# A change to a kernel

A Trainium2 kernel in Tile for eight cores. Each change is traced through the code before it is run; then its result is given, and at the end why.

## The inputs

From the reference program:

~~~python
kernel_name = 'mk_decoder_preln_d1_seqx_r8_0d26a7'
~~~

The reference program's inputs, by name, type and shape, before any split over the cores:

~~~text
x: bfloat16 [4, 256, 256]
ctx_1024: bfloat16 [4, 256, 128]
L0_attn_q_w: bfloat16 [256, 256]
L0_attn_q_b: bfloat16 [256]
L0_attn_k_w: bfloat16 [256, 256]
L0_attn_k_b: bfloat16 [256]
L0_attn_v_w: bfloat16 [256, 256]
L0_attn_v_b: bfloat16 [256]
L0_attn_o_w: bfloat16 [256, 256]
L0_attn_o_b: bfloat16 [256]
L0_xattn_Wq: bfloat16 [128, 128]
L0_xattn_bq: bfloat16 [128]
L0_xattn_Wk: bfloat16 [128, 128]
L0_xattn_bk: bfloat16 [128]
L0_ffn_W1: bfloat16 [1024, 256]
L0_ffn_W2: bfloat16 [256, 1024]
L0_ffn_W3: bfloat16 [1024, 256]
~~~

## The kernel

This version passes the check below.

~~~python
import ml_dtypes
import numpy as np
import concourse.bass as bass
from concourse import mybir
BF = mybir.dt.bfloat16
F32 = mybir.dt.float32
ALU = mybir.AluOpType
ACT = mybir.ActivationFunctionType
AX = mybir.AxisListType
ENG = mybir.EngineType
CORES = ("core_a", "core_b", "hbm")
def input_shard_spec():
    return {
        "x": (("core_a", "core_b"), None, None),
        "ctx_1024": (("core_a", "core_b"), None, None),
        "L0_ffn_W1": (CORES, None),
        "L0_ffn_W3": (CORES, None),
        "L0_ffn_W2": (CORES, None),
    }
def _hadamard(n):
    h = np.ones((1, 1), np.float32)
    while h.shape[0] < n:
        h = np.block([[h, h], [h, -h]])
    return h
def _signs():
    h8 = _hadamard(8)
    s = np.zeros((32, 4, 2, 8, 32), np.float32)
    for d in range(32):
        for jj in range(4):
            for jl in range(2):
                s[d, jj, jl, :, d] = h8[:, 2 * jj + jl]
    return s.reshape(128, 512)
def kernel(tc, ins, outs):
    nc = tc.nc
    out = outs[0]
    bf = ml_dtypes.bfloat16
    c1_np = np.concatenate([np.eye(128), np.kron(np.eye(8), np.ones((16, 16)))], axis=1).astype(bf)
    c2_np = np.concatenate([_hadamard(128) / 32.0, _signs()], axis=1).astype(bf)
    c3_np = np.zeros((128, 2, 257), np.float32)
    for m in range(2):
        c3_np[:, m, m * 128 : (m + 1) * 128] = np.eye(128)
    c3_np[:, :, 0:256] -= 1.0 / 256
    c3_np[:, :, 256] = 1.0 / 256
    c1_dram = nc.inline_tensor(c1_np, name="c1")
    c2_dram = nc.inline_tensor(c2_np, name="c2")
    c3_dram = nc.inline_tensor(c3_np.astype(bf), name="c3")
    V, S, T, G = nc.vector, nc.scalar, nc.tensor, nc.gpsimd
    def row(ap):
        return ap.rearrange("(a d) -> a d", a=1)
    with (
        tc.sbuf_pool(name="sb", bufs=1) as sb,
        tc.psum_pool(name="pm", bufs=4) as p_m,
        tc.psum_pool(name="pw", bufs=2) as p_w,
        tc.psum_pool(name="pe", bufs=1) as p_e,
        tc.psum_pool(name="pf", bufs=1) as p_f,
        tc.manual_schedule(engines={ENG.PE, ENG.Activation, ENG.DVE, ENG.Pool}),
    ):
        def ps(pool, shape, dtype=F32):
            return pool.tile(shape, dtype, name="bank", tag="bank")
        def tile(name, shape, dtype=BF):
            return sb.tile(shape, dtype, name=name)
        w13a = tile("w13a", [128, 8, 2, 2, 128])
        w2a = tile("w2a", [128, 8, 256])
        every = tile("every", [128, 8, 256])
        xb = tile("xb", [128, 2, 256])
        wkT = tile("wkT", [128, 2, 256])
        wvT = tile("wvT", [128, 2, 256])
        wqT = tile("wqT", [128, 2, 256])
        won = tile("won", [128, 2, 256])
        c1 = tile("c1s", [128, 256])
        c2 = tile("c2s", [128, 640])
        cx = tile("cx", [128, 2, 128])
        wxq = tile("wxq", [128, 128])
        wxk = tile("wxk", [128, 128])
        cI = tile("cI", [128, 2, 257])
        w13s = tile("w13s", [128, 2, 2, 128])
        w2n = tile("w2n", [128, 256])
        def wrows(ap):
            return ap.rearrange("(c p) i -> p c i", p=128)
        SP = nc.sync
        half = T.snap(T.partition_id() % 2)
        SP.dma_start(out=xb[:], in_=ins["x"][0].rearrange("(h p) d -> p h d", p=128))
        S.dma_start(out=c1[:], in_=c1_dram[:, :])
        SP.dma_start(out=cx[:], in_=ins["ctx_1024"][0].rearrange("(h p) c -> p h c", p=128))
        SP.dma_start_transpose(out=wkT[:], in_=ins["L0_attn_k_w"][:, :])
        SP.dma_start_transpose(out=wqT[:], in_=ins["L0_attn_q_w"][:, :])
        SP.dma_start_transpose(out=wvT[:], in_=ins["L0_attn_v_w"][:, :])
        SP.dma_start_transpose(out=w13s[:, 0], in_=ins["L0_ffn_W1"][:, :])
        SP.dma_start_transpose(out=w13s[:, 1], in_=ins["L0_ffn_W3"][:, :])
        ident, mask = c1[:, 0:128], c1[:, 128:256]
        had, sgn = c2[:, 0:128], c2[:, 128:640].rearrange("p (l f) -> p l f", l=2)
        S.preload_act_table_set("natural_log_exp_and_others")
        S.dma_start(out=won[:], in_=wrows(ins["L0_attn_o_w"]))
        dum = tile("dum", [128, 256])
        kb = tile("kb", [128, 256])
        vb = tile("vb", [128, 256])
        qb = tile("qb", [128, 256])
        ob = tile("ob", [128, 256])
        obcol = tile("obcol", [128, 2])
        nmean = tile("nmean", [128, 257])
        bq = tile("bq", [128, 1])
        ones2 = tile("ones2", [128, 128])
        sd = tile("sd", [128, 2, 128])
        sdT = tile("sdT", [128, 2, 128])
        onec = tile("onec", [128, 1])
        vext = tile("vext", [128, 2, 2, 129])
        for z in (dum, kb, qb, vb, ob):
            V.memset(z[:], 0.0)
            if z is kb or z is qb:
                V.memset(z[0:2, :], 1.0)
        V.memset(ones2[:], 0.0)
        V.memset(ones2[0:2, :], 1.0)
        V.memset(sd[:], 0.0)
        V.memset(nmean[:, 0:256], -1.0 / 256)
        V.memset(nmean[:, 256:257], 1.0 / 256)
        V.memset(onec[:], 1.0 / 256)
        V.memset(vext[:, :, :, 128:129], 1.0)
        G.dma_start(out=wxq[:], in_=ins["L0_xattn_Wq"][:, :])
        G.dma_start(out=wxk[:], in_=ins["L0_xattn_Wk"][:, :])
        G.dma_start(out=kb[0:1, :], in_=row(ins["L0_attn_k_b"]))
        G.dma_start(out=bq[:], in_=ins["L0_xattn_bq"].rearrange("(d a) -> d a", a=1))
        G.dma_start(out=ob[0:1, :], in_=row(ins["L0_attn_o_b"]))
        G.dma_start(out=qb[0:1, :], in_=row(ins["L0_attn_q_b"]))
        G.dma_start(out=obcol[:], in_=ins["L0_attn_o_b"].rearrange("(j d) -> d j", d=128))
        G.dma_start(out=vb[0:1, :], in_=row(ins["L0_attn_v_b"]))
        G.dma_start(out=w2n[:], in_=ins["L0_ffn_W2"].rearrange("d (j f) -> (d j) f", j=4))
        G.dma_start(out=c2[:], in_=c2_dram[:, :])
        G.dma_start(out=cI[:], in_=c3_dram[:, :, :])
        pdum = ps(p_f, [128, 256])
        def warm(n):
            for _ in range(n):
                T.matmul(pdum[:], dum[:, 0:128], dum[:], start=True, stop=True)
        warm(10)
        st = tile("st", [128, 2, 6], F32)
        mv = tile("mv", [128, 2, 2], F32)
        lnv = tile("lnv", [128, 2], F32)
        rs = tile("rs", [128, 2], F32)
        xc = tile("xc", [128, 2, 256])
        xr = tile("xr", [128, 2, 256])
        xcT = tile("xcT", [128, 2, 2, 128])
        dg = tile("dg", [128, 2, 128])
        ctxT = tile("ctxT", [128, 256])
        mm_ = tile("mm", [128, 128])
        u_ = tile("u", [128, 1], F32)
        rT = tile("rT", [128, 256])
        woT = tile("woT", [128, 2, 256])
        woTc = tile("woTc", [128, 2, 257])
        def t_weight(pool, src):
            p_ = ps(pool, [128, 2, 256], BF)
            for c in range(2):
                for j in range(2):
                    T.transpose(p_[:, c, j * 128 : (j + 1) * 128], src[:, j, c * 128 : (c + 1) * 128], ident)
            return p_
        for h in range(2):
            V.bn_stats(out=st[:, h, :], in_=xb[:, h, :])
        for h in range(2):
            V.bn_aggr(out=mv[:, h, :], in_=st[:, h, :])
            V.tensor_scalar(out=xc[:, h, :], in0=xb[:, h, :], scalar1=mv[:, h, 0:1], scalar2=None, op0=ALU.subtract)
        pxT = [None, None]
        def t_x(h):
            pxT[h] = ps(p_m, [128, 2, 128], BF)
            for c in range(2):
                T.transpose(pxT[h][:, c, :], xc[:, h, c * 128 : (c + 1) * 128], ident)
            V.tensor_copy(out=xcT[:, h], in_=pxT[h][:])
        G.tensor_tensor(out=xr[:], in0=xb[:], in1=xc[:], op=ALU.subtract)
        S.activation(out=lnv[:], in_=mv[:, :, 1], func=ACT.Ln, bias=1e-5)
        S.activation(out=sd[:, :, 0:2], in_=lnv[:].unsqueeze(2).to_broadcast([128, 2, 2]), func=ACT.Exp, scale=0.5)
        S.activation(out=rs[:], in_=lnv[:], func=ACT.Exp, scale=-0.5)
        t_x(0)
        t_x(1)
        pcx = ps(p_w, [128, 256], BF)
        for h in range(2):
            T.transpose(pcx[:, h * 128 : (h + 1) * 128], cx[:, h, :], ident)
        S.copy(out=ctxT[:], in_=pcx[:])
        psd = ps(p_w, [128, 2, 128], BF)
        for h in range(2):
            T.transpose(psd[:, h, :], sd[:, h, :], ident)
        V.tensor_copy(out=sdT[:], in_=psd[:])
        nrs = tile("nrs", [128, 2], F32)
        V.tensor_scalar(out=nrs[:], in0=rs[:], scalar1=-1.0, scalar2=None, op0=ALU.mult)
        for h in range(2):
            V.tensor_scalar(out=dg[:, h, :], in0=ident, scalar1=rs[:, h : h + 1], scalar2=None, op0=ALU.mult)
        kp = tile("kp", [128, 2, 256])
        ek = tile("ek", [128, 2, 256], F32)
        xqT = tile("xqT", [128, 2, 128])
        qp = tile("qp", [128, 2, 128])
        eq = tile("eq", [128, 2, 128], F32)
        pkv = []
        def k_mm(h):
            p_ = ps(p_m, [128, 256])
            pkv.append(p_)
            for c in range(2):
                T.matmul(p_[:], xcT[:, h, c, :], wkT[:, c, :], start=(c == 0), stop=False)
            if h == 0:
                k_mm_bias(0)
        def k_mm_bias(h):
            T.matmul(pkv[h][:], sdT[:, h, :], kb[:], start=False, stop=True)
        def v_mm(pool, h):
            p_ = ps(pool, [128, 256])
            for c in range(2):
                T.matmul(p_[:], xcT[:, h, c, :], wvT[:, c, :], start=(c == 0), stop=False)
            T.matmul(p_[:], sdT[:, h, :], vb[:], start=False, stop=True)
            return p_
        def k_relu(h):
            S.activation(out=ek[:, h, :], in_=pkv[h][:], func=ACT.Relu, scale=nrs[:, h : h + 1], bias=1.0)
        def k_exp(h):
            S.activation(out=ek[:, h, :], in_=ek[:, h, :], func=ACT.Exp, scale=-1.0)
        def k_max(h):
            V.scalar_tensor_tensor(out=kp[:, h, :], in0=pkv[h][:], scalar=rs[:, h : h + 1], in1=ek[:, h, :], op0=ALU.mult, op1=ALU.max)
        def v_out(h, p_):
            S.activation(
                out=vext[:, h, :, 0:128], in_=p_[:].rearrange("p (c e) -> p c e", c=2), func=ACT.Copy, scale=rs[:, h : h + 1]
            )
        xcf, dgf = xc[:].rearrange("p h d -> p (h d)"), dg[:].rearrange("p h t -> p (h t)")
        mx = tile("mx", [128, 2], F32)
        sm = tile("sm", [128, 2], F32)
        pr = tile("pr", [128, 2, 256])
        dgs = tile("dgs", [128, 2, 257])
        aT = tile("aT", [128, 2, 257])
        wos = tile("wos", [128, 2], F32)
        def e_exp(m):
            S.activation(out=pr[:, m, :], in_=pen[:, m, :], func=ACT.Exp, bias=mx[:, m : m + 1], accum_out=sm[:, m : m + 1])
        def e_diag(m):
            V.reciprocal(out=sm[:, m : m + 1], in_=sm[:, m : m + 1])
            V.tensor_scalar(out=dgs[:, m, :], in0=cI[:, m, :], scalar1=sm[:, m : m + 1], scalar2=None, op0=ALU.mult)
        k_mm(0)
        k_relu(0)
        pM = ps(p_e, [128, 129])
        T.matmul(pM[:, 0:128], wxq[:], wxk[:], start=True, stop=True)
        T.matmul(pM[:, 128:129], wxk[:], bq[:], start=True, stop=True)
        S.copy(out=mm_[:], in_=pM[:, 0:128])
        k_mm(1)
        pxq = ps(p_w, [128, 2, 128])
        for c in range(2):
            T.matmul(pxq[:, c, :], xcf[:, bass.ds(half * 256 + c * 128, 128)], dgf[:, bass.ds(half * 128, 128)], start=True, stop=True)
        k_mm_bias(1)
        V.tensor_copy(out=xqT[:], in_=pxq[:])
        pwo = t_weight(p_w, won)
        V.tensor_copy(out=woT[:], in_=pwo[:])
        V.tensor_copy(out=u_[:], in_=pM[:, 128:129])
        k_relu(1)
        k_exp(0)
        pR = ps(p_w, [128, 258])
        T.matmul(pR[:, 0:256], mm_[:], ctxT[:], start=True, stop=True)
        for c in range(2):
            for j in range(2):
                T.matmul(pR[:, 256 + c : 257 + c], won[:, j, c * 128 : (c + 1) * 128], onec[:], start=(j == 0), stop=(j == 1))
        k_exp(1)
        V.tensor_copy(out=wos[:], in_=pR[:, 256:258])
        V.tensor_copy(out=woTc[:, :, 256], in_=pR[:, 256:258])
        V.tensor_scalar(out=rT[:], in0=pR[:, 0:256], scalar1=u_[:], scalar2=None, op0=ALU.add)
        for c in range(2):
            G.tensor_scalar(out=woTc[:, c, 0:256], in0=woT[:, c, :], scalar1=wos[:, c : c + 1], scalar2=None, op0=ALU.subtract)
        cc_ctx = tc.collective(
            replica_groups=[list(range(8))], shared_outs=[w13a[:], w2a[:], every[:]], sems=6
        )
        cc = cc_ctx.__enter__()
        inc13 = cc.remote_dma_broadcast_einops(
            w13a[:].rearrange("p r w c h -> p r (w c h)"), w13s[:].rearrange("p w c h -> p (w c h)"),
            remote_sem=cc.sems[0], repeat="R p f -> S p R f",
        )
        k_max(0)
        pq = ps(p_m, [128, 2, 128])
        for j in range(2):
            T.matmul(pq[:, j, :], qb[:, j * 128 : (j + 1) * 128], ones2[:], start=True, stop=False)
            for c in range(2):
                T.matmul(pq[:, j, :], wqT[:, c, j * 128 : (j + 1) * 128], xqT[:, c, :], start=False, stop=(c == 1))
        S.activation(out=eq[:], in_=pq[:], func=ACT.Relu, scale=-1.0, bias=1.0)
        pv0 = v_mm(p_m, 0)
        v_out(0, pv0)
        pv1 = v_mm(p_w, 1)
        v_out(1, pv1)
        pen = ps(p_e, [128, 2, 256])
        for m in range(2):
            T.matmul(pen[:, m, :], rT[:, m * 128 : (m + 1) * 128], ctxT[:], start=True, stop=True)
        w2u = tile("w2u", [128, 256])
        w2s = tile("w2s", [128, 256])
        pu = ps(p_w, [128, 256])
        for l in range(2):
            T.matmul(pu[:], w2n[:, l * 128 : (l + 1) * 128], sgn[:, l, :], start=(l == 0), stop=(l == 1))
        S.activation(out=eq[:], in_=eq[:], func=ACT.Exp, scale=-1.0)
        S.copy(out=w2u[:], in_=pu[:])
        k_max(1)
        V.tensor_reduce(out=mx[:], in_=pen[:], axis=AX.X, op=ALU.max, negate=True)
        e_exp(0)
        e_exp(1)
        kvbd = tile("kvbd", [128, 2, 128])
        kz = tile("kz", [128, 2, 128])
        an = tile("an", [128, 2, 128])
        ksum = tile("ksum", [128, 2], F32)
        rz = tile("rz", [128, 2, 128], F32)
        pk = ps(p_m, [128, 2, 129])
        for c in range(2):
            for h in range(2):
                T.matmul(pk[:, c, :], kp[:, h, c * 128 : (c + 1) * 128], vext[:, h, c, :], start=(h == 0), stop=(h == 1))
        V.tensor_copy(out=ksum[:], in_=pk[:, :, 128])
        V.tensor_tensor(out=qp[:], in0=eq[:], in1=pq[:], op=ALU.max)
        for c in range(2):
            V.tensor_scalar(out=kz[:, c, :], in0=mask, scalar1=ksum[:, c : c + 1], scalar2=None, op0=ALU.mult)
        V.tensor_tensor(out=kvbd[:], in0=pk[:, :, 0:128], in1=mask.unsqueeze(1).to_broadcast([128, 2, 128]), op=ALU.mult)
        p1 = ps(p_m, [128, 257])
        for c in range(2):
            T.matmul(p1[:], obcol[:, c : c + 1].to_broadcast([128, 128]), nmean[:], start=(c == 0), stop=False)
        T.matmul(p1[:, 0:256], ident, xcf[:, bass.ds(half * 256, 256)], start=False, stop=False)
        T.matmul(p1[:, 0:256], ones2[:], ob[:], start=False, stop=False)
        pz = ps(p_m, [128, 2, 128])
        for c in range(2):
            T.matmul(pz[:, c, :], kz[:, c, :], qp[:, c, :], start=True, stop=True)
        p1T = ps(p_m, [128, 2, 128])
        for j in range(2):
            T.matmul(p1T[:, j, :], xcf[:, bass.ds(half * 256 + j * 128, 128)], ident, start=(j == 0), stop=False)
            T.matmul(p1T[:, j, :], ob[:, j * 128 : (j + 1) * 128], ones2[:], start=False, stop=False)
            for c in range(2):
                T.matmul(p1T[:, j, :], nmean[:, 0:128], obcol[:, c : c + 1].to_broadcast([128, 128]), start=False, stop=False)
        pa = ps(p_m, [128, 2, 128])
        for c in range(2):
            T.matmul(pa[:, c, :], kvbd[:, c, :], qp[:, c, :], start=True, stop=True)
        pv2 = ps(p_w, [128, 256])
        T.matmul(pv2[:], had, w2u[:], start=True, stop=True)
        S.activation(out=rz[:], in_=pz[:], func=ACT.Ln, bias=1e-6)
        S.activation(out=rz[:], in_=rz[:], func=ACT.Exp, scale=-1.0)
        S.copy(out=w2s[:], in_=pv2[:])
        inc2 = cc.remote_dma_broadcast_einops(w2a[:], w2s[:], remote_sem=cc.sems[1], repeat="R p f -> S p R f")
        e_diag(0)
        e_diag(1)
        pat = []
        for n in range(2):
            pat.append(ps((p_e, p_w)[n], [128, 257]))
            for m in range(2):
                T.matmul(pat[n][:], pr[:, m, n * 128 : (n + 1) * 128], dgs[:, m, :], start=(m == 0), stop=(m == 1))
        V.tensor_tensor(out=an[:], in0=pa[:], in1=rz[:], op=ALU.mult)
        for c in range(2):
            T.matmul(p1[:], an[:, c, :], woTc[:, c, :], start=False, stop=(c == 1))
        for j in range(2):
            for c in range(2):
                T.matmul(p1T[:, j, :], woTc[:, c, j * 128 : (j + 1) * 128], an[:, c, :], start=False, stop=(j == 1 and c == 1))
        x1T = tile("x1T", [128, 2, 128])
        x1 = tile("x1", [128, 257], F32)
        st2 = tile("st2", [128, 6], F32)
        mv2 = tile("mv2", [128, 2], F32)
        rs2 = tile("rs2", [128, 1], F32)
        m2 = tile("m2", [128, 1], F32)
        S.copy(out=aT[:, 0, :], in_=pat[0][:])
        V.tensor_copy(out=aT[:, 1, :], in_=pat[1][:])
        V.bn_stats(out=st2[:], in_=p1[:, 0:256])
        S.copy(out=x1T[:], in_=p1T[:])
        V.bn_aggr(out=mv2[:], in_=st2[:])
        S.activation(out=rs2[:], in_=mv2[:, 1:2], func=ACT.Ln, bias=1e-5)
        S.activation(out=rs2[:], in_=rs2[:], func=ACT.Exp, scale=-0.5)
        V.tensor_copy(out=x1[:], in_=p1[:])
        p_x = ps(p_w, [128, 256])
        T.matmul(p_x[:], ident, xr[:].rearrange("p h d -> p (h d)")[:, bass.ds(half * 256, 256)], start=True, stop=True)
        py = ps(p_m, [128, 257])
        for c in range(2):
            T.matmul(py[:], x1T[:, c, :], aT[:, c, :], start=(c == 0), stop=(c == 1))
        x2 = tile("x2", [128, 256])
        x2r = tile("x2r", [128, 256], F32)
        V.scalar_tensor_tensor(out=x2[:], in0=py[:, 0:256], scalar=rs2[:], in1=x1[:, 0:256], op0=ALU.mult, op1=ALU.add)
        st3 = tile("st3", [128, 6], F32)
        mv3 = tile("mv3", [128, 2], F32)
        rs3 = tile("rs3", [128, 1], F32)
        rs3b = tile("rs3b", [128, 1])
        x2T = tile("x2T", [128, 2, 128])
        x3T = tile("x3T", [128, 2, 128])
        warm(4)
        p3 = ps(p_e, [128, 2, 128], BF)
        for c in range(2):
            T.transpose(p3[:, c, :], x2[:, c * 128 : (c + 1) * 128], ident)
        S.copy(out=x2T[:], in_=p3[:])
        V.bn_stats(out=st3[:], in_=x2[:])
        V.bn_aggr(out=mv3[:], in_=st3[:])
        S.activation(out=rs3[:], in_=mv3[:, 1:2], func=ACT.Ln, bias=1e-5)
        S.activation(out=rs3b[:], in_=rs3[:], func=ACT.Exp, scale=-0.5)
        S.preload_act_table_set("silu_and_others")
        V.scalar_tensor_tensor(out=m2[:], in0=py[:, 256:257], scalar=rs2[:], in1=x1[:, 256:257], op0=ALU.mult, op1=ALU.add)
        V.scalar_tensor_tensor(out=x2r[:], in0=p_x[:], scalar=m2[:], in1=x2[:], op0=ALU.add, op1=ALU.add)
        cc.wait_inc(cc.sems[0], inc13, acquire=[w13a[:]])
        cc.wait_inc(cc.sems[1], inc2, acquire=[w2a[:]])
        gs = tile("gs", [128, 8, 128])
        hT = tile("hT", [128, 8, 128])
        def up(dst, w, j, src):
            for c in range(2):
                T.matmul(dst, w13a[:, j, w, c, :], src[:, c, :], start=(c == 0), stop=(c == 1))
        pl = [ps(p_w, [128, 4, 128]) for _ in range(2)]
        for j in range(3):
            up(pl[j // 4][:, j % 4, :], 1, j, x2T)
        prs = ps(p_e, [128, 128])
        T.matmul(prs[:], rs3b[:].to_broadcast([128, 128]), ident, start=True, stop=True)
        V.tensor_tensor(out=x3T[:], in0=x2T[:], in1=prs[:].unsqueeze(1).to_broadcast([128, 2, 128]), op=ALU.mult)
        V.tensor_copy(out=rs3[:], in_=rs3b[:])
        for j in range(3, 8):
            up(pl[j // 4][:, j % 4, :], 1, j, x2T)
        ls = tile("ls", [128, 6, 128])
        V.tensor_copy(out=ls[:, 0:4, :], in_=pl[0][:])
        V.tensor_copy(out=ls[:, 4:6, :], in_=pl[1][:, 0:2, :])
        pf = ps(p_f, [128, 256])
        def down(j):
            T.matmul(
                pf[:].rearrange("p (r d) -> p r d", r=8), hT[:, j, :], w2a[:, :, j * 32 : (j + 1) * 32],
                start=(j == 0), stop=(j == 7),
            )
        for b, n in ((0, 2), (2, 2), (4, 2), (6, 1), (7, 1)):
            pg = ps(p_m if b < 7 else p_e, [128, n, 128])
            for i in range(n):
                up(pg[:, i, :], 0, b + i, x3T)
            S.activation(out=gs[:, b : b + n, :], in_=pg[:], func=ACT.Silu)
            V.tensor_tensor(
                out=hT[:, b : b + n, :], in0=ls[:, b : b + n, :] if b < 6 else pl[1][:, b - 4 : b - 4 + n, :],
                in1=gs[:, b : b + n, :], op=ALU.mult,
            )
        for j in range(8):
            down(j)
        xf = tile("xf", [128, 256])
        V.scalar_tensor_tensor(out=xf[:], in0=pf[:], scalar=rs3[:], in1=x2r[:], op0=ALU.mult, op1=ALU.add)
        pieces = [slice(0, 16), slice(16, 53), slice(53, 90), slice(90, 128)]
        incs = [
            cc.remote_dma_broadcast_einops(every[p], xf[p], remote_sem=cc.sems[2 + k], repeat="R p f -> S p R f")
            for k, p in enumerate(pieces)
        ]
        for k, p in enumerate(pieces):
            cc.wait_inc(cc.sems[2 + k], incs[k], acquire=[every[p]])
        cc_ctx.__exit__(None, None, None)
        for k, p in enumerate(pieces):
            SP.dma_start(out=out.rearrange("b (h p) d -> p (b h) d", p=128)[p], in_=every[p])
~~~

## The check

Each version is built for the chip and then run in the instruction-level simulator with its race detector on. The run must end, and the outputs must be finite and agree with the reference within bounds. A version can fail by a data race, a semaphore race, a deadlock, NaN or inf, wrong values, a read of memory that it has not written, or a refusal by the build. The simulator fills memory that was never written with NaN and refuses most reads of bytes that still belong to an earlier tile. Tile gives a tile its slot at its first write; tiles of one tag take their slots in the order in which the code first writes them, while other ready work may be reordered; a deadlock over slots is found when the kernel is built.

## Change 1, to the kernel above

~~~diff
--- before.py
+++ after.py
@@ -75,22 +75,20 @@
         cI = tile("cI", [128, 2, 257])
         w13s = tile("w13s", [128, 2, 2, 128])
         w2n = tile("w2n", [128, 256])
-        def wrows(ap):
-            return ap.rearrange("(c p) i -> p c i", p=128)
         SP = nc.sync
         half = T.snap(T.partition_id() % 2)
         SP.dma_start(out=xb[:], in_=ins["x"][0].rearrange("(h p) d -> p h d", p=128))
         S.dma_start(out=c1[:], in_=c1_dram[:, :])
         SP.dma_start(out=cx[:], in_=ins["ctx_1024"][0].rearrange("(h p) c -> p h c", p=128))
         SP.dma_start_transpose(out=wkT[:], in_=ins["L0_attn_k_w"][:, :])
+        SP.dma_start_transpose(out=wvT[:], in_=ins["L0_attn_v_w"][:, :])
         SP.dma_start_transpose(out=wqT[:], in_=ins["L0_attn_q_w"][:, :])
-        SP.dma_start_transpose(out=wvT[:], in_=ins["L0_attn_v_w"][:, :])
         SP.dma_start_transpose(out=w13s[:, 0], in_=ins["L0_ffn_W1"][:, :])
         SP.dma_start_transpose(out=w13s[:, 1], in_=ins["L0_ffn_W3"][:, :])
         ident, mask = c1[:, 0:128], c1[:, 128:256]
         had, sgn = c2[:, 0:128], c2[:, 128:640].rearrange("p (l f) -> p l f", l=2)
         S.preload_act_table_set("natural_log_exp_and_others")
-        S.dma_start(out=won[:], in_=wrows(ins["L0_attn_o_w"]))
+        S.dma_start(out=won[:], in_=ins["L0_attn_o_w"].rearrange("(c p) i -> p c i", p=128))
         dum = tile("dum", [128, 256])
         kb = tile("kb", [128, 256])
         vb = tile("vb", [128, 256])
@@ -100,32 +98,27 @@
         nmean = tile("nmean", [128, 257])
         bq = tile("bq", [128, 1])
         ones2 = tile("ones2", [128, 128])
-        sd = tile("sd", [128, 2, 128])
-        sdT = tile("sdT", [128, 2, 128])
-        onec = tile("onec", [128, 1])
         vext = tile("vext", [128, 2, 2, 129])
-        for z in (dum, kb, qb, vb, ob):
+        for z in (dum, kb, vb, qb, ob):
             V.memset(z[:], 0.0)
             if z is kb or z is qb:
                 V.memset(z[0:2, :], 1.0)
         V.memset(ones2[:], 0.0)
         V.memset(ones2[0:2, :], 1.0)
-        V.memset(sd[:], 0.0)
         V.memset(nmean[:, 0:256], -1.0 / 256)
         V.memset(nmean[:, 256:257], 1.0 / 256)
-        V.memset(onec[:], 1.0 / 256)
         V.memset(vext[:, :, :, 128:129], 1.0)
         G.dma_start(out=wxq[:], in_=ins["L0_xattn_Wq"][:, :])
         G.dma_start(out=wxk[:], in_=ins["L0_xattn_Wk"][:, :])
+        G.dma_start(out=bq[:], in_=ins["L0_xattn_bq"].rearrange("(d a) -> d a", a=1))
         G.dma_start(out=kb[0:1, :], in_=row(ins["L0_attn_k_b"]))
-        G.dma_start(out=bq[:], in_=ins["L0_xattn_bq"].rearrange("(d a) -> d a", a=1))
+        G.dma_start(out=vb[0:1, :], in_=row(ins["L0_attn_v_b"]))
+        G.dma_start(out=qb[0:1, :], in_=row(ins["L0_attn_q_b"]))
+        G.dma_start(out=cI[:], in_=c3_dram[:, :, :])
         G.dma_start(out=ob[0:1, :], in_=row(ins["L0_attn_o_b"]))
-        G.dma_start(out=qb[0:1, :], in_=row(ins["L0_attn_q_b"]))
         G.dma_start(out=obcol[:], in_=ins["L0_attn_o_b"].rearrange("(j d) -> d j", d=128))
-        G.dma_start(out=vb[0:1, :], in_=row(ins["L0_attn_v_b"]))
         G.dma_start(out=w2n[:], in_=ins["L0_ffn_W2"].rearrange("d (j f) -> (d j) f", j=4))
         G.dma_start(out=c2[:], in_=c2_dram[:, :])
-        G.dma_start(out=cI[:], in_=c3_dram[:, :, :])
         pdum = ps(p_f, [128, 256])
         def warm(n):
             for _ in range(n):
@@ -133,124 +126,101 @@
         warm(10)
         st = tile("st", [128, 2, 6], F32)
         mv = tile("mv", [128, 2, 2], F32)
-        lnv = tile("lnv", [128, 2], F32)
         rs = tile("rs", [128, 2], F32)
-        xc = tile("xc", [128, 2, 256])
-        xr = tile("xr", [128, 2, 256])
-        xcT = tile("xcT", [128, 2, 2, 128])
-        dg = tile("dg", [128, 2, 128])
+        xn = tile("xn", [128, 2, 256])
+        xc = tile("xc", [128, 2, 257])
+        xnT = tile("xnT", [128, 2, 2, 128])
         ctxT = tile("ctxT", [128, 256])
         mm_ = tile("mm", [128, 128])
         u_ = tile("u", [128, 1], F32)
         rT = tile("rT", [128, 256])
-        woT = tile("woT", [128, 2, 256])
         woTc = tile("woTc", [128, 2, 257])
-        def t_weight(pool, src):
-            p_ = ps(pool, [128, 2, 256], BF)
-            for c in range(2):
-                for j in range(2):
-                    T.transpose(p_[:, c, j * 128 : (j + 1) * 128], src[:, j, c * 128 : (c + 1) * 128], ident)
-            return p_
-        for h in range(2):
-            V.bn_stats(out=st[:, h, :], in_=xb[:, h, :])
-        for h in range(2):
-            V.bn_aggr(out=mv[:, h, :], in_=st[:, h, :])
-            V.tensor_scalar(out=xc[:, h, :], in0=xb[:, h, :], scalar1=mv[:, h, 0:1], scalar2=None, op0=ALU.subtract)
-        pxT = [None, None]
-        def t_x(h):
-            pxT[h] = ps(p_m, [128, 2, 128], BF)
-            for c in range(2):
-                T.transpose(pxT[h][:, c, :], xc[:, h, c * 128 : (c + 1) * 128], ident)
-            V.tensor_copy(out=xcT[:, h], in_=pxT[h][:])
-        G.tensor_tensor(out=xr[:], in0=xb[:], in1=xc[:], op=ALU.subtract)
-        S.activation(out=lnv[:], in_=mv[:, :, 1], func=ACT.Ln, bias=1e-5)
-        S.activation(out=sd[:, :, 0:2], in_=lnv[:].unsqueeze(2).to_broadcast([128, 2, 2]), func=ACT.Exp, scale=0.5)
-        S.activation(out=rs[:], in_=lnv[:], func=ACT.Exp, scale=-0.5)
-        t_x(0)
-        t_x(1)
-        pcx = ps(p_w, [128, 256], BF)
-        for h in range(2):
-            T.transpose(pcx[:, h * 128 : (h + 1) * 128], cx[:, h, :], ident)
-        S.copy(out=ctxT[:], in_=pcx[:])
-        psd = ps(p_w, [128, 2, 128], BF)
-        for h in range(2):
-            T.transpose(psd[:, h, :], sd[:, h, :], ident)
-        V.tensor_copy(out=sdT[:], in_=psd[:])
-        nrs = tile("nrs", [128, 2], F32)
-        V.tensor_scalar(out=nrs[:], in0=rs[:], scalar1=-1.0, scalar2=None, op0=ALU.mult)
-        for h in range(2):
-            V.tensor_scalar(out=dg[:, h, :], in0=ident, scalar1=rs[:, h : h + 1], scalar2=None, op0=ALU.mult)
         kp = tile("kp", [128, 2, 256])
         ek = tile("ek", [128, 2, 256], F32)
-        xqT = tile("xqT", [128, 2, 128])
         qp = tile("qp", [128, 2, 128])
         eq = tile("eq", [128, 2, 128], F32)
-        pkv = []
-        def k_mm(h):
-            p_ = ps(p_m, [128, 256])
-            pkv.append(p_)
-            for c in range(2):
-                T.matmul(p_[:], xcT[:, h, c, :], wkT[:, c, :], start=(c == 0), stop=False)
-            if h == 0:
-                k_mm_bias(0)
-        def k_mm_bias(h):
-            T.matmul(pkv[h][:], sdT[:, h, :], kb[:], start=False, stop=True)
-        def v_mm(pool, h):
-            p_ = ps(pool, [128, 256])
-            for c in range(2):
-                T.matmul(p_[:], xcT[:, h, c, :], wvT[:, c, :], start=(c == 0), stop=False)
-            T.matmul(p_[:], sdT[:, h, :], vb[:], start=False, stop=True)
-            return p_
-        def k_relu(h):
-            S.activation(out=ek[:, h, :], in_=pkv[h][:], func=ACT.Relu, scale=nrs[:, h : h + 1], bias=1.0)
-        def k_exp(h):
-            S.activation(out=ek[:, h, :], in_=ek[:, h, :], func=ACT.Exp, scale=-1.0)
-        def k_max(h):
-            V.scalar_tensor_tensor(out=kp[:, h, :], in0=pkv[h][:], scalar=rs[:, h : h + 1], in1=ek[:, h, :], op0=ALU.mult, op1=ALU.max)
-        def v_out(h, p_):
-            S.activation(
-                out=vext[:, h, :, 0:128], in_=p_[:].rearrange("p (c e) -> p c e", c=2), func=ACT.Copy, scale=rs[:, h : h + 1]
-            )
-        xcf, dgf = xc[:].rearrange("p h d -> p (h d)"), dg[:].rearrange("p h t -> p (h t)")
         mx = tile("mx", [128, 2], F32)
         sm = tile("sm", [128, 2], F32)
         pr = tile("pr", [128, 2, 256])
         dgs = tile("dgs", [128, 2, 257])
         aT = tile("aT", [128, 2, 257])
-        wos = tile("wos", [128, 2], F32)
-        def e_exp(m):
+        def rstd1(h):
+            S.activation(out=rs[:, h : h + 1], in_=mv[:, h, 1:2], func=ACT.Ln, bias=1e-5)
+            S.activation(out=rs[:, h : h + 1], in_=rs[:, h : h + 1], func=ACT.Exp, scale=-0.5)
+        def norm(h):
+            V.tensor_scalar(
+                out=xn[:, h, :], in0=xb[:, h, :], scalar1=mv[:, h, 0:1], scalar2=rs[:, h : h + 1],
+                op0=ALU.subtract, op1=ALU.mult,
+            )
+        def t_x(h):
+            p_ = ps(p_m, [128, 2, 128], BF)
+            for c in range(2):
+                T.transpose(p_[:, c, :], xn[:, h, c * 128 : (c + 1) * 128], ident)
+            V.tensor_copy(out=xnT[:, h], in_=p_[:])
+        for h in range(2):
+            V.bn_stats(out=st[:, h, :], in_=xb[:, h, :])
+            V.bn_aggr(out=mv[:, h, :], in_=st[:, h, :])
+            rstd1(h)
+        pcx = ps(p_w, [128, 256], BF)
+        for h in range(2):
+            T.transpose(pcx[:, h * 128 : (h + 1) * 128], cx[:, h, :], ident)
+        S.copy(out=ctxT[:], in_=pcx[:])
+        pM = ps(p_e, [128, 129])
+        norm(0)
+        norm(1)
+        t_x(0)
+        t_x(1)
+        T.matmul(pM[:, 0:128], wxq[:], wxk[:], start=True, stop=True)
+        S.copy(out=mm_[:], in_=pM[:, 0:128])
+        def proj(p_, h, w, bias):
+            for c in range(2):
+                T.matmul(p_[:], xnT[:, h, c, :], w[:, c, :], start=(c == 0), stop=False)
+            T.matmul(p_[:], ones2[:], bias[:], start=False, stop=True)
+        def elu_relu(e, p):
+            S.activation(out=e, in_=p, func=ACT.Relu, scale=-1.0, bias=1.0)
+        def elu_exp(e):
+            S.activation(out=e, in_=e, func=ACT.Exp, scale=-1.0)
+        def elu_max(o, e, p):
+            V.tensor_tensor(out=o, in0=e, in1=p, op=ALU.max)
+        pk_ = [ps(p_m, [128, 256]) for _ in range(2)]
+        proj(pk_[0], 0, wkT, kb)
+        elu_relu(ek[:, 0, :], pk_[0][:])
+        elu_exp(ek[:, 0, :])
+        T.matmul(pM[:, 128:129], wxk[:], bq[:], start=True, stop=True)
+        V.tensor_copy(out=u_[:], in_=pM[:, 128:129])
+        pR = ps(p_w, [128, 256])
+        T.matmul(pR[:], mm_[:], ctxT[:], start=True, stop=True)
+        proj(pk_[1], 1, wkT, kb)
+        elu_relu(ek[:, 1, :], pk_[1][:])
+        elu_exp(ek[:, 1, :])
+        V.tensor_scalar(out=rT[:], in0=pR[:], scalar1=u_[:], scalar2=None, op0=ALU.add)
+        elu_max(kp[:, 0, :], ek[:, 0, :], pk_[0][:])
+        for h in range(2):
+            pv = ps(p_m, [128, 256])
+            proj(pv, h, wvT, vb)
+            S.copy(out=vext[:, h, :, 0:128], in_=pv[:].rearrange("p (c e) -> p c e", c=2))
+        pen = ps(p_e, [128, 2, 256])
+        for m in range(2):
+            T.matmul(pen[:, m, :], rT[:, m * 128 : (m + 1) * 128], ctxT[:], start=True, stop=True)
+        elu_max(kp[:, 1, :], ek[:, 1, :], pk_[1][:])
+        V.tensor_reduce(out=mx[:], in_=pen[:], axis=AX.X, op=ALU.max, negate=True)
+        pq = ps(p_m, [128, 2, 128])
+        xnTf = xnT[:].rearrange("p h c t -> p (h c t)")
+        for j in range(2):
+            T.matmul(pq[:, j, :], qb[:, j * 128 : (j + 1) * 128], ones2[:], start=True, stop=False)
+            for c in range(2):
+                T.matmul(
+                    pq[:, j, :], wqT[:, c, j * 128 : (j + 1) * 128], xnTf[:, bass.ds(half * 256 + c * 128, 128)],
+                    start=False, stop=(c == 1),
+                )
+        elu_relu(eq[:], pq[:])
+        elu_exp(eq[:])
+        elu_max(qp[:], eq[:], pq[:])
+        for m in range(2):
             S.activation(out=pr[:, m, :], in_=pen[:, m, :], func=ACT.Exp, bias=mx[:, m : m + 1], accum_out=sm[:, m : m + 1])
-        def e_diag(m):
-            V.reciprocal(out=sm[:, m : m + 1], in_=sm[:, m : m + 1])
-            V.tensor_scalar(out=dgs[:, m, :], in0=cI[:, m, :], scalar1=sm[:, m : m + 1], scalar2=None, op0=ALU.mult)
-        k_mm(0)
-        k_relu(0)
-        pM = ps(p_e, [128, 129])
-        T.matmul(pM[:, 0:128], wxq[:], wxk[:], start=True, stop=True)
-        T.matmul(pM[:, 128:129], wxk[:], bq[:], start=True, stop=True)
-        S.copy(out=mm_[:], in_=pM[:, 0:128])
-        k_mm(1)
-        pxq = ps(p_w, [128, 2, 128])
-        for c in range(2):
-            T.matmul(pxq[:, c, :], xcf[:, bass.ds(half * 256 + c * 128, 128)], dgf[:, bass.ds(half * 128, 128)], start=True, stop=True)
-        k_mm_bias(1)
-        V.tensor_copy(out=xqT[:], in_=pxq[:])
-        pwo = t_weight(p_w, won)
-        V.tensor_copy(out=woT[:], in_=pwo[:])
-        V.tensor_copy(out=u_[:], in_=pM[:, 128:129])
-        k_relu(1)
-        k_exp(0)
-        pR = ps(p_w, [128, 258])
-        T.matmul(pR[:, 0:256], mm_[:], ctxT[:], start=True, stop=True)
-        for c in range(2):
-            for j in range(2):
-                T.matmul(pR[:, 256 + c : 257 + c], won[:, j, c * 128 : (c + 1) * 128], onec[:], start=(j == 0), stop=(j == 1))
-        k_exp(1)
-        V.tensor_copy(out=wos[:], in_=pR[:, 256:258])
-        V.tensor_copy(out=woTc[:, :, 256], in_=pR[:, 256:258])
-        V.tensor_scalar(out=rT[:], in0=pR[:, 0:256], scalar1=u_[:], scalar2=None, op0=ALU.add)
-        for c in range(2):
-            G.tensor_scalar(out=woTc[:, c, 0:256], in0=woT[:, c, :], scalar1=wos[:, c : c + 1], scalar2=None, op0=ALU.subtract)
+        for h in range(2):
+            G.tensor_scalar(out=xc[:, h, 0:256], in0=xb[:, h, :], scalar1=mv[:, h, 0:1], scalar2=None, op0=ALU.subtract)
+        G.tensor_copy(out=xc[:, :, 256], in_=mv[:, :, 0])
         cc_ctx = tc.collective(
             replica_groups=[list(range(8))], shared_outs=[w13a[:], w2a[:], every[:]], sems=6
         )
@@ -259,70 +229,59 @@
             w13a[:].rearrange("p r w c h -> p r (w c h)"), w13s[:].rearrange("p w c h -> p (w c h)"),
             remote_sem=cc.sems[0], repeat="R p f -> S p R f",
         )
-        k_max(0)
-        pq = ps(p_m, [128, 2, 128])
-        for j in range(2):
-            T.matmul(pq[:, j, :], qb[:, j * 128 : (j + 1) * 128], ones2[:], start=True, stop=False)
-            for c in range(2):
-                T.matmul(pq[:, j, :], wqT[:, c, j * 128 : (j + 1) * 128], xqT[:, c, :], start=False, stop=(c == 1))
-        S.activation(out=eq[:], in_=pq[:], func=ACT.Relu, scale=-1.0, bias=1.0)
-        pv0 = v_mm(p_m, 0)
-        v_out(0, pv0)
-        pv1 = v_mm(p_w, 1)
-        v_out(1, pv1)
-        pen = ps(p_e, [128, 2, 256])
-        for m in range(2):
-            T.matmul(pen[:, m, :], rT[:, m * 128 : (m + 1) * 128], ctxT[:], start=True, stop=True)
-        w2u = tile("w2u", [128, 256])
-        w2s = tile("w2s", [128, 256])
-        pu = ps(p_w, [128, 256])
-        for l in range(2):
-            T.matmul(pu[:], w2n[:, l * 128 : (l + 1) * 128], sgn[:, l, :], start=(l == 0), stop=(l == 1))
-        S.activation(out=eq[:], in_=eq[:], func=ACT.Exp, scale=-1.0)
-        S.copy(out=w2u[:], in_=pu[:])
-        k_max(1)
-        V.tensor_reduce(out=mx[:], in_=pen[:], axis=AX.X, op=ALU.max, negate=True)
-        e_exp(0)
-        e_exp(1)
         kvbd = tile("kvbd", [128, 2, 128])
         kz = tile("kz", [128, 2, 128])
         an = tile("an", [128, 2, 128])
         ksum = tile("ksum", [128, 2], F32)
         rz = tile("rz", [128, 2, 128], F32)
+        w2u = tile("w2u", [128, 256])
+        w2s = tile("w2s", [128, 256])
         pk = ps(p_m, [128, 2, 129])
         for c in range(2):
             for h in range(2):
                 T.matmul(pk[:, c, :], kp[:, h, c * 128 : (c + 1) * 128], vext[:, h, c, :], start=(h == 0), stop=(h == 1))
         V.tensor_copy(out=ksum[:], in_=pk[:, :, 128])
-        V.tensor_tensor(out=qp[:], in0=eq[:], in1=pq[:], op=ALU.max)
         for c in range(2):
             V.tensor_scalar(out=kz[:, c, :], in0=mask, scalar1=ksum[:, c : c + 1], scalar2=None, op0=ALU.mult)
         V.tensor_tensor(out=kvbd[:], in0=pk[:, :, 0:128], in1=mask.unsqueeze(1).to_broadcast([128, 2, 128]), op=ALU.mult)
+        xcf = xc[:].rearrange("p h d -> p (h d)")
         p1 = ps(p_m, [128, 257])
         for c in range(2):
             T.matmul(p1[:], obcol[:, c : c + 1].to_broadcast([128, 128]), nmean[:], start=(c == 0), stop=False)
-        T.matmul(p1[:, 0:256], ident, xcf[:, bass.ds(half * 256, 256)], start=False, stop=False)
+        T.matmul(p1[:], ident, xcf[:, bass.ds(half * 257, 257)], start=False, stop=False)
         T.matmul(p1[:, 0:256], ones2[:], ob[:], start=False, stop=False)
         pz = ps(p_m, [128, 2, 128])
         for c in range(2):
             T.matmul(pz[:, c, :], kz[:, c, :], qp[:, c, :], start=True, stop=True)
+        S.activation(out=rz[:], in_=pz[:], func=ACT.Ln, bias=1e-6)
+        S.activation(out=rz[:], in_=rz[:], func=ACT.Exp, scale=-1.0)
         p1T = ps(p_m, [128, 2, 128])
         for j in range(2):
-            T.matmul(p1T[:, j, :], xcf[:, bass.ds(half * 256 + j * 128, 128)], ident, start=(j == 0), stop=False)
+            T.matmul(p1T[:, j, :], xcf[:, bass.ds(half * 257 + j * 128, 128)], ident, start=(j == 0), stop=False)
             T.matmul(p1T[:, j, :], ob[:, j * 128 : (j + 1) * 128], ones2[:], start=False, stop=False)
             for c in range(2):
                 T.matmul(p1T[:, j, :], nmean[:, 0:128], obcol[:, c : c + 1].to_broadcast([128, 128]), start=False, stop=False)
         pa = ps(p_m, [128, 2, 128])
         for c in range(2):
             T.matmul(pa[:, c, :], kvbd[:, c, :], qp[:, c, :], start=True, stop=True)
+        for c in range(2):
+            pwo = ps(p_w, [128, 257])
+            for j in range(2):
+                T.matmul(pwo[:], won[:, j, c * 128 : (c + 1) * 128], cI[:, j, :], start=(j == 0), stop=(j == 1))
+            (S.copy, V.tensor_copy)[c](out=woTc[:, c, :], in_=pwo[:])
+        def e_diag(m):
+            V.reciprocal(out=sm[:, m : m + 1], in_=sm[:, m : m + 1])
+            V.tensor_scalar(out=dgs[:, m, :], in0=cI[:, m, :], scalar1=sm[:, m : m + 1], scalar2=None, op0=ALU.mult)
+        e_diag(0)
+        e_diag(1)
+        pu = ps(p_w, [128, 256])
+        for l in range(2):
+            T.matmul(pu[:], w2n[:, l * 128 : (l + 1) * 128], sgn[:, l, :], start=(l == 0), stop=(l == 1))
+        S.copy(out=w2u[:], in_=pu[:])
         pv2 = ps(p_w, [128, 256])
         T.matmul(pv2[:], had, w2u[:], start=True, stop=True)
-        S.activation(out=rz[:], in_=pz[:], func=ACT.Ln, bias=1e-6)
-        S.activation(out=rz[:], in_=rz[:], func=ACT.Exp, scale=-1.0)
         S.copy(out=w2s[:], in_=pv2[:])
         inc2 = cc.remote_dma_broadcast_einops(w2a[:], w2s[:], remote_sem=cc.sems[1], repeat="R p f -> S p R f")
-        e_diag(0)
-        e_diag(1)
         pat = []
         for n in range(2):
             pat.append(ps((p_e, p_w)[n], [128, 257]))
@@ -348,9 +307,7 @@
         S.activation(out=rs2[:], in_=mv2[:, 1:2], func=ACT.Ln, bias=1e-5)
         S.activation(out=rs2[:], in_=rs2[:], func=ACT.Exp, scale=-0.5)
         V.tensor_copy(out=x1[:], in_=p1[:])
-        p_x = ps(p_w, [128, 256])
-        T.matmul(p_x[:], ident, xr[:].rearrange("p h d -> p (h d)")[:, bass.ds(half * 256, 256)], start=True, stop=True)
-        py = ps(p_m, [128, 257])
+        py = ps(p_w, [128, 257])
         for c in range(2):
             T.matmul(py[:], x1T[:, c, :], aT[:, c, :], start=(c == 0), stop=(c == 1))
         x2 = tile("x2", [128, 256])
@@ -373,7 +330,7 @@
         S.activation(out=rs3b[:], in_=rs3[:], func=ACT.Exp, scale=-0.5)
         S.preload_act_table_set("silu_and_others")
         V.scalar_tensor_tensor(out=m2[:], in0=py[:, 256:257], scalar=rs2[:], in1=x1[:, 256:257], op0=ALU.mult, op1=ALU.add)
-        V.scalar_tensor_tensor(out=x2r[:], in0=p_x[:], scalar=m2[:], in1=x2[:], op0=ALU.add, op1=ALU.add)
+        G.tensor_scalar(out=x2r[:], in0=x2[:], scalar1=m2[:], scalar2=None, op0=ALU.add)
         cc.wait_inc(cc.sems[0], inc13, acquire=[w13a[:]])
         cc.wait_inc(cc.sems[1], inc2, acquire=[w2a[:]])
         gs = tile("gs", [128, 8, 128])
~~~

### Trace

1. Hunks in order.
   - SP DMAs: `wvT` and `wqT` transposes swap. `wrows` is inlined.
   - Tiles `sd`, `sdT`, `onec` and their memsets go. Memset and Pool DMA order changes, and `cI` is loaded earlier.
   - `xn` and `xnT` replace `xcT`, `dg`, `lnv`, `xr`, `woT`. `xc` grows to `[128, 2, 257]`.
   - K, V, Q projections read normalised `xnT` with `ones2` biases.
   - `xc` is written by Pool before the collective opens.
   - `p1` takes 257 columns from `xcf`; `p1T` uses stride 257.
   - `woTc` comes from `won` times `cI`, through two `p_w` banks. `pu`, `pv2` and `e_diag` move.
   - `p_x` goes, `py` moves to `p_w`, and `x2r` moves to Pool.

2. Names. Does anything still read a removed name? After the diff, `xcf` is redefined before `p1`, `e_diag` before its calls, and `w2u`, `w2s` before `pu`. `xr`, `wos`, `woT`, `nrs`, `dgf`, `sdT`, `onec`, `lnv` have no reader left. `wrows` had one use, now inlined. No dangling name.

3. Biases. `kb` rows 0 and 1 are set to 1.0, then the DMA overwrites row 0 with the bias; rows 2 to 127 are zero. `ones2` has rows 0 and 1 at one. So `T.matmul(p_[:], ones2[:], bias[:])` adds b+1 for K. For V, row 1 of `vb` is zero, so b alone is added. `qb` as stationary and `ones2` as moving gives b_o+1 on every token. With p = z+1, `Relu(scale=-1, bias=1)` gives max(-z,0), Exp with scale -1 gives exp(min(z,0)), and max with p gives elu(z)+1. The former scaling by `rs` after the matmul is now inside `xn`, so nothing is applied twice or lost.

4. Q indexing. `xnT` is [p, h, c, t], flat h*256 + c*128 + t. The read `bass.ds(half * 256 + c * 128, 128)` gives 0 and 128 for half 0, 256 and 384 for half 1, ending at 512. This is the core's half, transposed, and matches `wqT[:, c, ...]`.

5. Mean path. `xc[:, h, 0:256]` is x minus mean; column 256 is the mean. `T.matmul(p1[:], ident, xcf[:, bass.ds(half * 257, 257)])` ends at 514, the tile's width. Column 256 of `p1` collects mean(ob) from `nmean`, mean of x, and later the `woTc` mean column: the mean of the residual stream. `p1T` reads 257 + 128 + 128 = 513 at most, without the mean column. `m2` then holds the full mean, so `x2r = x2 + m2` equals the old sum with `p_x`. Rounding the mean to bf16 is small beside the rounding of the output. An offset of 257 bf16 elements is 514 bytes, a multiple of the element size, as the Trainium skill's SBUF page requires.

6. `woTc`. For c, the sum over j of `won[:, j, c*128:...]` transposed times `cI[:, j, :]` gives Wo transposed times (I - 1/256), plus a mean column of 1/256. That is what the old subtraction built. Output 257 fp32 is 1028 bytes, inside a 2 KiB bank. `cI` is fully loaded by its DMA before use.

7. PSUM flags. The skill's PSUM page says a starting matmul clears the bits of the whole bank in its quadrants. Can one clear a group still open?
   - `p1T`: only j=0's first matmul starts; j=1's first finds clear bits and overwrites; the later `woTc` terms add.
   - `p1`: one start, over all 257 columns.
   - `pq`: j=0 is complete before j=1 starts; the same holds for `pk` and its c groups.
   - `pM`: column 128's start leaves columns 0:128 data in place, and those are read by `mm_`, which Tile orders against the later write to that bank.
   All hold.

8. Slots of `p_m` (4). First writes: t_x0, t_x1, pk_0, pk_1, pv0, pv1, pq, pk, p1, pz, p1T, pa, then pg.
   - pv0, pv1 need the `xnT` copies, already required by the projections.
   - pq needs pk_0 released by `elu_max(kp[:, 0])`. The vector queue reaches it after `rT`, which needs only `pR` and `u_`, both earlier on PE than pq.
   - pk needs pk_1, released by `kp[:, 1]`, which pk reads anyway.
   - p1 and pz need the `vext` copies; p1T needs pq, released by `qp`; pa needs pk, released by `kvbd`, which pa reads.
   - pg tiles follow p1, pz, p1T, pa, all read before.
   No cycle.

9. Slots of `p_w` (2). Order: pcx, pR, pwo0, pwo1, pu, pv2, pat[1], py, pl0, pl1.
   - pwo0 waits for `ctxT`; pwo1 for `rT`.
   - pu waits for the scalar copy of pwo0, behind the two `rz` activations, which need only pz, earlier on PE.
   - pv2 waits for the vector copy of pwo1, behind `kvbd`.
   - pat[1] waits for `w2u`, py for `w2s`, pl0 for `aT[:, 1]`, pl1 for the `m2` read of py.
   The `m2` instruction depends on py, `rs2` and `x1`, none behind pl1 on PE. Is the loss of a bank to py felt earlier? Its only partner is pat[1], copied before py multiplies by `aT`. Clear.

10. Slots of `p_e` (1). pM, pen, pat[0], p3, prs, pg of b=7. pen waits for `u_`, which pen's operand `rT` needs too. pat[0] waits for both `pr` activations. `pen`'s max follows `kp[:, 1]` on the vector queue, whose inputs come from PE work before pen; the `pr` activations follow `eq` and pq, and pq is after pen on PE without needing `pr`. No cycle.

11. Operand rules. Pool's compute touches only `xb`, `mv`, `xc`, `x2`, `m2`, `x2r`, all SBUF. `norm` has two pointer scalars, both F32. `elu_max` has one PSUM input. All compute operands start at partition zero. Reductions write F32.

12. Pool order and collective. `xc` writes need only `xb` and `mv` and stand before the collective opens, so `p1` cannot hang on it. `x2r` stands before `wait_inc`, behind the first two broadcasts on Pool, and its operands come only from local work. `w2s` still feeds `inc2`. Semaphores and acquire lists are untouched. How the collective's signals are issued is not in the printed lines. The transposes all remain on SP, one stream, before the collective.

13. First-read coverage. `vext` gets columns 0:128 from the copies and 128 from the memset. `xc` is written in all 514 columns, `woTc` in all 257 for both c. `sm` comes from `accum_out` before `e_diag`.

14. Weighing. No fault was found. The riskiest new access is `xcf[:, bass.ds(half * 257, 257)]`, closed by `G.tensor_copy(out=xc[:, :, 256], in_=mv[:, :, 0])` filling the last column and by the exact bound of 514. The tight `p_w` chain closes in step 9. The forecast is that the version passes.

Verdict before the run: it passes the check (chance of passing: 90 in 100).

### Result

The version passed the check.

## Why change 1 passed

A near version produced NaN or inf:

~~~text
concourse.bass_interp.WorkerFailure: Worker process crashed during simulation: 1 (exit code 1), 2 (exit code 1)
Worker 1 raised bass_rust.NonfiniteError: dt.float32@bank_259_set:[[256, 128], [1, 256]]_acted has 13 nonfinite elements, 0.0396728515625%
(The other workers' errors are in this exception's `raised`, and on stderr.)
~~~

From that version to this one:

~~~diff
--- before.py
+++ after.py
@@ -177,11 +177,14 @@
                 T.matmul(p_[:], xnT[:, h, c, :], w[:, c, :], start=(c == 0), stop=False)
             T.matmul(p_[:], ones2[:], bias[:], start=False, stop=True)
-        def elu_exp(e, p):
-            S.activation(out=e, in_=p, func=ACT.Exp, bias=-1.0)
+        def elu_relu(e, p):
+            S.activation(out=e, in_=p, func=ACT.Relu, scale=-1.0, bias=1.0)
+        def elu_exp(e):
+            S.activation(out=e, in_=e, func=ACT.Exp, scale=-1.0)
         def elu_max(o, e, p):
-            V.scalar_tensor_tensor(out=o, in0=e, scalar=1.0, in1=p, op0=ALU.min, op1=ALU.max)
+            V.tensor_tensor(out=o, in0=e, in1=p, op=ALU.max)
         pk_ = [ps(p_m, [128, 256]) for _ in range(2)]
         proj(pk_[0], 0, wkT, kb)
-        elu_exp(ek[:, 0, :], pk_[0][:])
+        elu_relu(ek[:, 0, :], pk_[0][:])
+        elu_exp(ek[:, 0, :])
         T.matmul(pM[:, 128:129], wxk[:], bq[:], start=True, stop=True)
         V.tensor_copy(out=u_[:], in_=pM[:, 128:129])
@@ -189,5 +192,6 @@
         T.matmul(pR[:], mm_[:], ctxT[:], start=True, stop=True)
         proj(pk_[1], 1, wkT, kb)
-        elu_exp(ek[:, 1, :], pk_[1][:])
+        elu_relu(ek[:, 1, :], pk_[1][:])
+        elu_exp(ek[:, 1, :])
         V.tensor_scalar(out=rT[:], in0=pR[:], scalar1=u_[:], scalar2=None, op0=ALU.add)
         elu_max(kp[:, 0, :], ek[:, 0, :], pk_[0][:])
@@ -210,5 +214,6 @@
                     start=False, stop=(c == 1),
                 )
-        elu_exp(eq[:], pq[:])
+        elu_relu(eq[:], pq[:])
+        elu_exp(eq[:])
         elu_max(qp[:], eq[:], pq[:])
         for m in range(2):
~~~

The place most easily broken is the exponential in the K and Q feature map. The matmul leaves p = z + 1 in PSUM, and z has no upper bound. `elu_relu` forms max(1 - p, 0), which is never negative. `elu_exp(e)` with `scale=-1.0` therefore yields at most 1, whatever z is.

The near version differs only here. It ran `func=ACT.Exp, bias=-1.0` straight on PSUM, giving exp(z), and clamped afterwards with `scalar=1.0` and `op0=ALU.min`. Above about 88, exp exceeds the fp32 range. The message counts 13 nonfinite elements on an activation of a "bank" tile laid out as 128 by 256: 13 of 32768 is the printed 0.0396728515625%. That is likely `pk_[0]`, `pk_[1]` or `pq`; the message does not say which.

The later min would turn +inf into 1, so the formula is right on paper. The rule comes from the message: the simulator raises on a nonfinite activation result. What the near version does on a chip is not run.

The rest holds through exact bounds: `half * 257` plus 257 ends at 514, and every bank reuse waits only on work issued earlier.

The trace in hindsight. The forecast was right. The pass rests on steps 8 to 10 for the slots, step 7 for the open groups, and step 5 for the new 257-column reads. Step 3 reached the deciding formula, "exp(min(z,0))", but used it only for algebra; it never asked whether the exponent's input is bounded, which is what the near version got wrong. Step 12 left the issue of the collective's signals open, and the printed lines still do not show it. The `wait_inc` calls themselves hold no engine: `wait_inc` by default only declares that a count will come and executes nothing; later reads and writes of the acquired buffers wait.

To carry over. When a change rewrites an ELU-style feature map, check that the clamp comes before Exp, so that the exponent's input is bounded; a min placed after Exp leaves an intermediate that can overflow, and the simulator rejects it when it does.
